# A change to a kernel

A Trainium2 kernel in raw Bass. Each change is traced through the code before it is run; then its result is given, and at the end why.

## The inputs

From the reference program:

~~~python
kernel_name = 'mk_adj_preln_d4_adj_64_9318b7'
~~~

The reference program's inputs, by name, type and shape:

~~~text
x: float32 [4096, 64]
adj: float32 [4096, 4096]
L0_gnn_t: float32 [1]
L1_gnn_W: float32 [2, 128, 64]
L2_gnn_weight: float32 [64, 64]
L2_gnn_bias: float32 [64]
L3_gnn_t: float32 [1]
L3_gnn_B: float32 [64, 64]
L3_gnn_W1: float32 [65, 256]
L3_gnn_b1: float32 [256]
L3_gnn_W2: float32 [256, 64]
L3_gnn_b2: float32 [64]
~~~

## The kernel

This version passes the check below. Parts that the changes do not touch are left out, as marked.

~~~python
from contextlib import ExitStack
import numpy as np
import concourse.bass as bass
from concourse import mybir
ALU = mybir.AluOpType
ACT = mybir.ActivationFunctionType
AX_X = mybir.AxisListType.X
F32 = mybir.dt.float32
F16 = mybir.dt.float16
BF16 = mybir.dt.bfloat16
U16 = mybir.dt.uint16
P = 128
N = 4096
D = 64
NT = N // P
W = 512
NC = N // W
TQ = 2
NQ = NT // TQ
BLK = TQ * W
EPS = 1e-5
PRO_GROUPS = 4
L0, L1A, L1B, L2, L3 = range(5)
SPLIT_SWEEPS = (L0, L1A, L1B, L3)
CACHED = tuple(range(0, NQ, 4))
RINGED = tuple(q for q in range(NQ) if q % 4)
NR = len(RINGED)
LAND = 8
LANDR = 6
RING = 4
SCALE = 4096.0
UNSCALE = 1.0 / (SCALE * SCALE)
NEIGH = 100
BIT = 128.0
L2_UNSCALE = 2.0 ** (127 - NEIGH) / SCALE
XW = 2 * D + 2
COLS = {}
# ... lines 38 to 42 left out
    _at += _n
NCOLS = _at
LN_STEPS = 5
EPI_LINKS = {L0: 4 + LN_STEPS, L1A: 0, L1B: LN_STEPS, L2: LN_STEPS, L3: LN_STEPS + 5}
def loaded(p):
    if p == L0:
        return list(range(NQ))
    return list(reversed(RINGED)) if p == L2 else list(RINGED)
def slot_use(p, s, q):
    first = q < LAND if p != L2 else q >= LAND
    return 2 * s + (0 if first else 1)
def split_no(p, c, q):
    if p == L0:
        return NQ * c + q
    before = {L1A: 0, L1B: 1, L3: 2}[p]
    return NQ * NC + NR * NC * before + NR * c + RINGED.index(q)
def ring_no(p, c, q):
    return NR * (NC * SPLIT_SWEEPS.index(p) + c) + RINGED.index(q)
def nat_no(p, c, i=0):
    return {L0: c, L1A: 8 + c, L1B: 16 + 2 * c + i, L2: 32 + 2 * c + i, L3: 48 + 2 * c + i}[p]
def tr_no(p, c, i=0):
    return {L1A: c, L1B: 8 + 2 * c + i, L2: 24 + c, L3: 32 + 3 * c + i}[p]
def row_no(p, c):
    return {L0: c, L1B: 8 + c, L2: 16 + c, L3: 24 + c}[p]
def ready_no(p, c):
    return {L0: 0, L2: NC}[p] + c
def h_no(p, c):
    return {L0: 0, L1B: NC, L2: 2 * NC, L3: 3 * NC}[p] + c
def x_no(p, c):
    return NC * p + c
def norm_no(p, c):
    return PRO_GROUPS + {L0: 0, L1B: NC, L2: 2 * NC, L3: 3 * NC}[p] + c
def link_base(p, c):
    return PROLOGUE_LINKS + sum(NC * EPI_LINKS[k] for k in range(p)) + EPI_LINKS[p] * c
PROLOGUE_LINKS = PRO_GROUPS * (LN_STEPS + 2)
STAGES = 8
LATE = range(8, 13)
HT_PE = {L0: None, L1A: None, L1B: 5, L2: 6, L3: 4}
HT_ACT = {L0: None, L1A: None, L1B: 6, L2: 7, L3: 5}
def stages_after(p, c, b, before, before2):
    found = []
    if p == L2 and isinstance(c, int) and c == 0:
        return found
    if p == L3 and isinstance(c, int) and c == 0:
        if b == 0:
            found += [(k, before2) for k in LATE]
        when = {0: 0, 1: 1, 2: 3, 3: 5, 4: 6, 5: 8, 6: 10, 7: 11, 8: 13}
        return found + [(k, before) for k, at in when.items() if at == b]
    if b % 2 and before:
        if before2 and before2[0] == p and STAGES + b // 2 in LATE:
            found.append((STAGES + b // 2, before2))
        found.append((b // 2, before))
    return found
def early_stages(p, c, before, before2):
    if p == L2 and isinstance(c, int) and c == 0:
        return [(k, before) for k in range(STAGES)]
    return []
def last_stages(before, before2):
    return [(k, before2) for k in LATE] + [(k, before) for k in (*range(STAGES), *LATE)]
def sweep_steps(eng, step, finish):
    for p in range(5):
        step(p, 0, 0, (p - 1, NC - 1, 1) if p else None, (p - 1, NC - 2, 0) if p else None)
        step(p, 1, 1, (p, 0, 0), None)
        with eng.Fori(2, NC - 1, 2) as c:
            step(p, c, 0, (p, c - 1, 1), (p, c - 2, 0))
            step(p, c + 1, 1, (p, c, 0), (p, c - 1, 1))
    finish((L3, NC - 1, 1), (L3, NC - 2, 0))
def gnn_kernel(nc, x_in, adj_in, wts_in, tri_in, out):
    x1_d = nc.dram_tensor("x1_rows", (P, NT * D), F32, kind="Internal").ap()
    x2_d = nc.dram_tensor("x2_rows", (P, NT * D), F32, kind="Internal").ap()
    x3_d = nc.dram_tensor("x3_rows", (P, NT * D), F32, kind="Internal").ap()
    rows_from = {L0: x_in, L1B: x1_d, L2: x2_d, L3: x3_d}
    rows_to = {L0: x1_d, L1B: x2_d, L2: x3_d, L3: out}
    with ExitStack() as ctx:
        def sb(name, shape, dt):
            return ctx.enter_context(nc.sbuf_tensor(name, shape, dt))
        def psum(name, shape, dt):
            return ctx.enter_context(nc.psum_tensor(name, shape, dt))
        def sem(name):
            return ctx.enter_context(nc.semaphore(name))
        cache = sb("cache", [P, NC * len(CACHED) * 2 * BLK], F16)
        ring = sb("ring", [P, RING, 2 * BLK], F16)
        land = sb("land", [P, LAND, BLK], F32)
        X = [sb(f"X{i}", [P, NT * XW], F16) for i in range(2)]
# ... lines 127 to 132 left out
        accBS = sb("accBS", [P, W], F32)
        natS = sb("natS", [P, 4 * (D + 1)], F32)
        xin = sb("xin", [P, 4 * D], F32)
        zS = sb("zS", [P, 4 * D], F32)
        tS = sb("tS", [P, 4 * D], F32)
        hS = sb("hS", [P, 4 * D], F32)
        rowsum = sb("rowsum", [P, NT], F32)
        st = sb("st", [P, 16], F32)
# ... lines 141 to 144 left out
        hbias = sb("hbias", [P, 2], F32)
        uS = ring[:, 0:2, :].rearrange("p a n -> p (a n)").bitcast(BF16)
        wS = ring[:, 2:4, :].rearrange("p a n -> p (a n)")
        hidS = land[:, 0, :]
        mS = land[:, 0, :].bitcast(BF16)
        yS = land[:, 4, 0:4 * D]
        x_all = cache[:, 15 * NT * P:16 * NT * P].bitcast(F32)
        pro = cache[:, 14 * NT * P:15 * NT * P].bitcast(F32)
        tri_f = cache[:, 13 * NT * P:14 * NT * P].bitcast(F32)
        accA = psum("accA", [P, 2, W], F32)
        spare = psum("spare", [P, 4, W], F32)
        nat = psum("nat", [P, W], F32)
        tr = psum("tr", [P, W], F32)
        landed = [sem(f"landed{i}") for i in range(LAND)]
        wts_in_s, tri_in_s, x_in_s = sem("wts_in"), sem("tri_in"), sem("x_in")
# ... lines 160 to 163 left out
        nat_done, nat_evac, nat_used = sem("nat_done"), sem("nat_evac"), sem("nat_used")
        tr_done, tr_evac = sem("tr_done"), sem("tr_evac")
# ... lines 166 to 174 left out
        u_ready = sem("u_ready")
        mask_ready = sem("mask_ready")
        tri_done = sem("tri_done")
        w_ready = sem("w_ready")
        w_used = sem("w_used")
        def wt(name, rows=P, lo=0, hi=None):
            a, b = COLS[name]
            return wts[0:rows, a + lo:(b if hi is None else a + hi)]
        def chunk_tiles(x, c, lo, n):
            v = x[:, bass.ds(c * (4 * XW), 4 * XW)].rearrange("p (t w) -> p t w", w=XW)
            return v[:, :, lo:lo + n]
        def tile(x, t, lo, n):
            return x[:, t * XW + lo:t * XW + lo + n]
        def cached(c, q, part, k=0, n=TQ):
            return cache[:, bass.ds(c * (len(CACHED) * 2 * BLK) + ((q // 4) * 2 + part) * BLK + k * W, n * W)]
        def ringed(r, part, k=0, n=TQ):
            return ring[:, r % RING, part * BLK + k * W:part * BLK + (k + n) * W]
        def rows4(t):
            return t[:, 0:4 * D].rearrange("p (t d) -> p t d", d=D)
        def spread(col):
            return col.rearrange("p (t o) -> p t o", o=1).to_broadcast([P, col.shape[1], D])
        def over_tiles(name):
            return wt(name).rearrange("p (o d) -> p o d", o=1).to_broadcast([P, 4, D])
        block = ctx.enter_context(nc.Block())
        @block.sync
        def _(sp):
            sp.dma_start(x_all, x_in).then_inc(x_in_s, 16)
            sp.dma_start(wts[:, :], wts_in).then_inc(wts_in_s, 16)
            sp.dma_start(tri_f[:, 0:2 * P], tri_in).then_inc(tri_in_s, 16)
            def step(p, c, par, before, before2):
                qs = loaded(p)
                for i, q in enumerate(qs):
                    if p == L0:
                        if i >= LAND:
                            sp.wait_ge(split_ready, split_no(p, c, q - LAND) + 1)
                        elif not (isinstance(c, int) and c == 0):
                            sp.wait_ge(split_ready, split_no(p, c - 1, q + LAND) + 1)
                    else:
                        if i >= LANDR:
                            pp, pc, pq = p, c, qs[i - LANDR]
                        elif isinstance(c, int) and c == 0:
                            pp, pc = p - 1, NC - 1
                            pq = [b for b in loaded(pp) if b % LAND == q % LAND][-1]
                        else:
                            pp, pc, pq = p, c - 1, qs[i + LANDR]
                        if pp == L2:
                            sp.wait_ge(mask_ready, NQ * pc + NQ - pq)
                        else:
                            sp.wait_ge(split_ready, split_no(pp, pc, pq) + 1)
                    sp.dma_start(land[:, q % LAND, :], adj_in[bass.ds(c * (NQ * P) + q * P, P), :])\
                        .then_inc(landed[q % LAND], 16)
            sweep_steps(sp, step, lambda before, before2: None)
        @block.gpsimd
        def _(pool):
            def inverse_root(number, ntile):
                pool.wait_ge(var_ready, number + 1)
                nc.gpsimd.tensor_tensor(rstd[:, 0:ntile], var[:, 0:ntile], power[:, 0:ntile], ALU.pow)\
                    .then_inc(rstd_ready, 1)
            def split_rows(p, c):
                nxt = X[(p + 1) % 2]
                hi, lo = chunk_tiles(nxt, c, 2, D), chunk_tiles(nxt, c, 2 + D, D)
                if p == L0:
                    pool.wait_ge(h_ready, h_no(p, c) + 1)
                    v = rows4(hS)
                elif p == L1A:
                    pool.wait_ge(x_ready, PRO_GROUPS + x_no(p, c))
                    pool.wait_ge(nat_evac, nat_no(p, c, 0) + 1)
                    nc.gpsimd.tensor_tensor(yS[:, :], natS[:, 0:4 * D], scale[:, 0:1].to_broadcast([P, 4 * D]), ALU.mult)\
                        .then_inc(nat_used, 1)
                    pool.wait_ge(nat_used, nat_no(p, c, 0) + 1)
                    v = rows4(yS)
                else:
                    pool.wait_ge(nat_evac, nat_no(p, c, 1) + 1)
                    v = rows4(natS)
                nc.gpsimd.tensor_copy(hi, v).then_inc(hi_rows, 1)
                pool.wait_ge(hi_rows, x_no(p, c) + 1)
                nc.gpsimd.tensor_tensor(lo, v, hi, ALU.subtract)\
                    .then_inc(x_ready if p in (L0, L1A) else nat_used, 1)
            def epilogue(e):
                p, c, par = e
                if p != L1A:
                    inverse_root(norm_no(p, c), 4)
                if p != L3:
                    split_rows(p, c)
            def step(p, c, par, before, before2):
                if before:
                    epilogue(before)
            nc.gpsimd.memset(power[:, :], -0.5).then_inc(power_ready, 1)
            nc.gpsimd.memset(scale[:, :], SCALE).then_inc(power_ready, 1)
            pool.wait_ge(power_ready, 2)
            for g in range(PRO_GROUPS):
                inverse_root(g, 8)
            sweep_steps(pool, step, lambda before, before2: epilogue(before))
        @block.scalar
        def _(act):
            def xin_read(p, c):
                if p == L0:
                    act.wait_ge(rows_used, c + 1)
                else:
                    act.wait_ge(nat_used, nat_no(p, c, 0) + 1)
            def epilogue(at, e):
                p, c, par = e
                if at == 0 and p in rows_from:
                    if not (isinstance(c, int) and c == 0):
                        xin_read(p, c - 1)
                    elif p != L0:
                        xin_read({L1B: L0, L2: L1B, L3: L2}[p], NC - 1)
                    act.dma_start(xin[:, :], rows_from[p][:, bass.ds(c * (4 * D), 4 * D)]).then_inc(rows_in, 16)
                if at == (0 if p == L2 else 1):
                    if p == L2:
                        act.wait_ge(w_used, 16 * (c + 1))
                    else:
                        act.wait_ge(ring_done, ring_no(p, c, NQ - 1) + 1)
                    if not (isinstance(c, int) and c == 0 and p == L0):
                        act.wait_ge(nat_done, nat_no(p, c, 0))
                    nc.scalar.activation(accS[:, :], accA[:, par, :], ACT.Copy,
                                         scale=L2_UNSCALE if p == L2 else UNSCALE).then_inc(acc_evac, 1)
                    if p == L0:
                        nc.scalar.activation(accBS[0:D + 2, :], spare[0:D + 2, par, :], ACT.Copy, scale=UNSCALE)\
                            .then_inc(accb_evac, 1)
                    if p in (L1A, L1B):
                        act.wait_ge(tr_done, tr_no(p, c, 0) + 1)
                        nc.scalar.activation(accBS[:, :], tr[:, 0:W // 2].bitcast(F16), ACT.Copy, scale=1.0 / SCALE)\
                            .then_inc(tr_evac, 1)
                if at == (2 if p == L2 else 3):
                    n = nat_no(p, c, 0)
                    act.wait_ge(nat_done, n + 1)
                    if not (isinstance(n, int) and n == 0):
                        act.wait_ge(nat_used, n)
                    width = 4 * (D + 1) if p == L0 else 4 * D
                    nc.scalar.activation(natS[:, 0:width], nat[:, 0:width],
                                         ACT.Tanh if p in (L1A, L1B) else ACT.Copy).then_inc(nat_evac, 1)
                if at == HT_ACT[p]:
                    i = 1 if p == L1B else 0
                    act.wait_ge(tr_done, tr_no(p, c, i) + 1)
                    nc.scalar.activation(accBS[0:D, :], tr[0:D, :], ACT.Copy).then_inc(tr_evac, 1)
                if at == {L1B: 7, L2: 8}.get(p):
                    n = nat_no(p, c, 1)
                    act.wait_ge(nat_done, n + 1)
                    act.wait_ge(nat_used, n)
                    nc.scalar.activation(natS[:, 0:4 * D], nat[:, 0:4 * D], ACT.Copy, scale=SCALE)\
                        .then_inc(nat_evac, 1)
                if p == L3 and at in (6, 7):
                    h = at - 6
                    act.wait_ge(tr_done, tr_no(p, c, 1 + h) + 1)
                    nc.scalar.activation(hidS[:, h * W:(h + 1) * W], tr[:, :], ACT.Tanh, bias=hbias[:, h:h + 1])\
                        .then_inc(tr_evac, 1)
                if p == L3 and at == 10:
                    n = nat_no(p, c, 1)
                    act.wait_ge(nat_done, n + 1)
                    act.wait_ge(nat_used, n)
                    nc.scalar.activation(natS[:, 0:4 * D], nat[:, 0:4 * D], ACT.Copy).then_inc(nat_evac, 1)
                if at == (12 if p == L3 else 7) and p in rows_to:
                    if p == L1B:
                        act.wait_ge(nat_used, nat_no(p, c, 0) + 1)
                    elif p == L3:
                        act.wait_ge(nat_used, nat_no(p, c, 1) + 1)
                    else:
                        act.wait_ge(rows_ready, ready_no(p, c) + 1)
                    act.dma_start(rows_to[p][:, bass.ds(c * (4 * D), 4 * D)], zS[:, :]).then_inc(rows_out, 16)
            def main(p, c, par, b):
                if p == L2:
                    pair = b
                    act.wait_ge(tri_done, 16 * c + pair + 1)
                    if pair >= 4 or not (isinstance(c, int) and c == 0):
                        act.wait_ge(w_used, 16 * c + pair - 3)
                    k = pair % 2
                    nc.scalar.activation(wS[:, (pair % 4) * 2 * W:(pair % 4 + 1) * 2 * W].bitcast(U16),
                                         spare[:, 2 * k:2 * k + 2, :].rearrange("p a b -> p (a b)"), ACT.Relu)\
                        .then_inc(w_ready, 1)
                    return
                q = b
                if q not in loaded(p):
                    return
                s = NC * p + c
                act.wait_ge(landed[q % LAND], (slot_use(p, s, q) + 1) * 16)
                if p == L0 and q in CACHED:
                    hi = cached(c, q, 0)
                else:
                    n = ring_no(p, c, q)
                    if not (isinstance(n, int) and n < RING):
                        act.wait_ge(ring_done, n - RING + 1)
                    if p == L3 and isinstance(c, int) and c == 0 and q == RINGED[2]:
                        act.wait_ge(w_used, 16 * NC)
                    hi = ringed(RINGED.index(q), 0)
                nc.scalar.activation(hi, land[:, q % LAND, :], ACT.Copy, scale=SCALE).then_inc(hi_ready, 1)
            def step(p, c, par, before, before2):
                for k, e in early_stages(p, c, before, before2):
                    epilogue(k, e)
                for b in range(NQ):
                    main(p, c, par, b)
                    for k, e in stages_after(p, c, b, before, before2):
                        epilogue(k, e)
            def finish(before, before2):
                for k, e in last_stages(before, before2):
                    epilogue(k, e)
                act.wait_ge(rows_out, 16 * 4 * NC)
            act.wait_ge(const_ready, 1)
            sweep_steps(act, step, finish)
        @block.vector
        def _(dve):
            class Links:
                def __init__(self, base):
                    self.base, self.n = base, 0
                def wait(self):
                    dve.wait_ge(link, self.base + self.n)
# ... lines 381 to 390 left out
            def variance(L, s0, ntile):
                L(nc.vector.tensor_reduce(st[:, 8:8 + ntile], s0.rearrange("p (t d) -> p t d", d=D), AX_X, ALU.add))
                nc.vector.tensor_scalar(var[:, 0:ntile], st[:, 8:8 + ntile], D * EPS, None, ALU.add)\
                    .then_inc(var_ready, 1)
            def norm_relu(L, t, h, ntile, number, scale):
                tv = t.rearrange("p (t d) -> p t d", d=D)
                dve.wait_ge(rstd_ready, number + 1)
                L(nc.vector.tensor_tensor(tv, tv, spread(rstd[:, 0:ntile]), ALU.mult))
                return nc.vector.tensor_scalar(h, t, 0.0, scale * float(np.sqrt(D)), ALU.max, ALU.mult)
            links = {}
            def epilogue(at, e):
                p, c, par = e
                if at == 0:
                    links[0] = Links(link_base(p, c))
                L = links[0]
                n0 = nat_no(p, c, 0)
# ... lines 407 to 409 left out
                def sums_in():
                    dve.wait_ge(nat_evac, n0 + 1)
                def rows_in_sbuf():
                    dve.wait_ge(rows_in, (k + 1) * 16)
                def rows_written():
                    if not (isinstance(k, int) and k == 0):
                        dve.wait_ge(rows_out, k * 16)
# ... lines 417 to 445 left out
                elif p in (L1B, L2):
                    at = at - 1 if p == L2 else at
                    if at == 3:
# ... lines 449 to 454 left out
                        if p == L2:
                            nc.vector.tensor_tensor(rows4(zS), rows4(tS), over_tiles("bias"), ALU.add)\
                                .then_inc(rows_ready, 1)
                            dve.wait_ge(rows_ready, ready_no(p, c) + 1)
                        centre(L, zS[:, :], tS[:, :], hS[:, :], 4)
                    if at == 4:
                        variance(L, hS[:, :], 4)
                    if at == 5:
                        norm_relu(L, tS[:, :], hS[:, :], 4, norm_no(p, c), 1.0).then_inc(h_ready, 1)
                else:
                    if at == 1:
                        rows_in_sbuf()
                        dve.wait_ge(tr_evac, tr_no(p, c, 0))
                        centre(L, xin[:, :], tS[:, :], hS[:, :], 4)
                    if at == 2:
                        variance(L, hS[:, :], 4)
                    if at == 3:
                        norm_relu(L, tS[:, :], hS[:, :], 4, norm_no(p, c), 1.0).then_inc(h_ready, 1)
                    if at == 4:
                        here = X[L3 % 2]
                        L(nc.vector.tensor_scalar(st[:, 0:4], rowsum[:, bass.ds(c * 4, 4)], -1.0 / SCALE, None,
                                                  ALU.mult))
                        L(nc.vector.tensor_tensor(rows4(tS), chunk_tiles(here, c, 2, D),
                                                  chunk_tiles(here, c, 2 + D, D), ALU.add))
                        L(nc.vector.tensor_tensor(rows4(yS), rows4(tS), spread(st[:, 0:4]), ALU.mult))
                        sums_in()
                        nc.vector.tensor_tensor(tS[:, :], xin[:, :], natS[:, 0:4 * D], ALU.add).then_inc(nat_used, 1)
                        dve.wait_ge(nat_used, n0 + 1)
                        L(nc.vector.tensor_tensor(tS[:, :], tS[:, :], yS[:, :], ALU.add))
                        L(nc.vector.tensor_tensor(rows4(yS), rows4(tS), over_tiles("b2"), ALU.add))
                    if at == 11:
                        rows_written()
                        dve.wait_ge(nat_evac, nat_no(p, c, 1) + 1)
                        nc.vector.tensor_tensor(zS[:, :], yS[:, :], natS[:, 0:4 * D], ALU.add).then_inc(nat_used, 1)
            def mask(c, b):
                q = NQ - 1 - b
                if q not in CACHED:
                    dve.wait_ge(landed[q % LAND], (slot_use(L2, NC * L2 + c, q) + 1) * 16)
                def src(i):
                    k = TQ - 1 - i
                    return cached(c, q, 0, k, 1) if q in CACHED else land[:, q % LAND, k * W:(k + 1) * W]
                if b == 0 and not (isinstance(c, int) and c == 0):
                    dve.wait_ge(tri_done, 16 * c - 3)
                for i in range(TQ):
                    out = uS[:, 0:W] if b == 0 and i == 0 else mS[:, (b % 2) * BLK + i * W:(b % 2) * BLK + (i + 1) * W]
                    last = nc.vector.tensor_scalar(out, src(i), 0.0, None, ALU.not_equal)
                    if b == 0 and i == 0:
                        last.then_inc(u_ready, 1)
                last.then_inc(mask_ready, 1)
            def main(p, c, par, b):
                if p == L2:
                    if b == 0:
                        mask(c, 0)
                    for i in range(TQ):
                        t = TQ * b + i
                        if i == 0 or b == 0:
                            dve.wait_ge(mask_ready, NQ * c + b + 1)
                        if t:
                            u = uS[:, (t % 8) * W:(t % 8 + 1) * W]
                            prev = uS[:, ((t - 1) % 8) * W:((t - 1) % 8 + 1) * W]
                            if t >= 8 or not (isinstance(c, int) and c == 0):
                                dve.wait_ge(tri_done, 16 * c + (t - 7) // 2 + 1)
                            dve.wait_ge(u_ready, NT * c + t)
                            nc.vector.tensor_tensor(u, mS[:, (b % 2) * BLK + i * W:(b % 2) * BLK + (i + 1) * W], prev,
                                                    ALU.add).then_inc(u_ready, 1)
                        if i == 0 and b < NQ - 1:
                            mask(c, b + 1)
                    return
                q = b
                if q not in loaded(p):
                    return
                n = split_no(p, c, q)
                dve.wait_ge(hi_ready, n + 1)
                if p == L0 and q in CACHED:
                    hi, lo = cached(c, q, 0), cached(c, q, 1)
                else:
                    hi, lo = ringed(RINGED.index(q), 0), ringed(RINGED.index(q), 1)
                nc.vector.scalar_tensor_tensor(out=lo, in0=land[:, q % LAND, :], scalar=SCALE, in1=hi,
                                               op0=ALU.mult, op1=ALU.subtract).then_inc(split_ready, 1)
            def step(p, c, par, before, before2):
                first = p == L0 and isinstance(c, int) and c == 0
                for k, e in early_stages(p, c, before, before2):
                    epilogue(k, e)
                for b in range(NQ):
                    if first and b % 4 == 0:
                        prologue_group(b // 4)
                    main(p, c, par, b)
                    for k, e in stages_after(p, c, b, before, before2):
                        epilogue(k, e)
            def finish(before, before2):
                for k, e in last_stages(before, before2):
                    epilogue(k, e)
            def prologue_group(g):
                L = Links(g * (LN_STEPS + 2))
# ... lines 549 to 572 left out
        def _(pe):
            def nat_free(n):
                if not (isinstance(n, int) and n == 0):
                    pe.wait_ge(nat_evac, n)
            def tr_free(n):
                if not (isinstance(n, int) and n == 0):
                    pe.wait_ge(tr_evac, n)
            def acc_ordinal(p, c):
                return NC * p + c
            def epilogue(at, e):
                p, c, par = e
                if at == 0 and p in (L1A, L1B):
# ... lines 585 to 587 left out
                    for j in range(4):
                        last = nc.tensor.transpose(tr[:, j * D:(j + 1) * D].bitcast(F16),
                                                   x[:, bass.ds(c * (4 * XW) + j * XW + 2, 2 * D)], ident16[:, :])
                    last.then_inc(tr_done, 1)
                if at == 1:
                    n = nat_no(p, c, 0)
                    nat_free(n)
                    pe.wait_ge(acc_evac, acc_ordinal(p, c) + 1)
                    if p == L0:
                        pe.wait_ge(accb_evac, c + 1)
                        for j in range(4):
                            o = nat[:, j * (D + 1):(j + 1) * (D + 1)]
# ... lines 600 to 610 left out
                    else:
                        for j in range(4):
                            last = nc.tensor.matmul(nat[:, j * D:(j + 1) * D], accS[:, j * P:(j + 1) * P],
                                                    wt("joinA", P, 0, D), start=True, stop=True)
                    last.then_inc(nat_done, 1)
                if at == HT_PE[p]:
                    n = tr_no(p, c, 1 if p == L1B else 0)
                    tr_free(n)
                    pe.wait_ge(h_ready, h_no(p, c) + 1)
                    for j in range(4):
                        last = nc.tensor.matmul(tr[0:D, j * P:(j + 1) * P], hS[:, j * D:(j + 1) * D], wt("ident"),
                                                start=True, stop=True)
                    last.then_inc(tr_done, 1)
                if at == {L1B: 6, L2: 8}.get(p):
                    n = nat_no(p, c, 1)
                    nat_free(n)
                    pe.wait_ge(tr_evac, tr_no(p, c, 1 if p == L1B else 0) + 1)
                    w = wt("l2w" if p == L1B else "bT", D)
                    for j in range(4):
                        last = nc.tensor.matmul(nat[:, j * D:(j + 1) * D], accBS[0:D, j * P:(j + 1) * P], w,
                                                start=True, stop=True)
                    last.then_inc(nat_done, 1)
                if at in (5, 6) and p == L3:
                    h = at - 5
                    n = tr_no(p, c, 1 + h)
                    tr_free(n)
                    nc.tensor.matmul(tr[:, :], wt("w1", D, h * P, (h + 1) * P), accBS[0:D, :], start=True, stop=True)\
                        .then_inc(tr_done, 1)
                if at == 8 and p == L3:
                    n = nat_no(p, c, 1)
                    nat_free(n)
                    pe.wait_ge(tr_evac, tr_no(p, c, 2) + 1)
                    for j in range(4):
                        for h in range(2):
                            last = nc.tensor.matmul(nat[:, j * D:(j + 1) * D],
                                                    hidS[:, h * W + j * P:h * W + (j + 1) * P],
                                                    wt("w2", P, h * D, (h + 1) * D), start=(h == 0), stop=(h == 1))
                    last.then_inc(nat_done, 1)
            def main(p, c, par, b, before):
                x = X[p % 2]
                if p == L2:
                    pair = b
                    triangle(c, pair)
                    if pair >= 2:
                        weigh(c, par, pair - 2)
                    elif before[0] == L2:
                        weigh(before[1], before[2], 14 + pair)
                    return
                q = b
                inring = q in RINGED
                if q in loaded(p):
                    pe.wait_ge(split_ready, split_no(p, c, q) + 1)
                if isinstance(c, int) and c == 0 and q % 2 == 0:
                    if p == L3:
                        pe.wait_ge(nat_used, nat_no(L2, q // 2, 1) + 1)
                    else:
                        pe.wait_ge(x_ready, q // 4 + 1 if p == L0 else PRO_GROUPS + x_no(p - 1, q // 2) + 1)
                for k in range(TQ):
                    t = TQ * q + k
                    first, end = t == 0, t == NT - 1
                    if inring:
                        hi, lo = (ringed(RINGED.index(q), part, k, 1) for part in range(2))
                    else:
                        hi, lo = (cached(c, q, part, k, 1) for part in range(2))
                    acc = accA[:, par, :]
                    both = tile(x, t, 2, 2 * D)
                    nc.tensor.matmul(acc, both, hi, start=first, stop=end and p == L0)
                    if p == L0:
                        accb = spare[0:D + 2, par, :]
                        nc.tensor.matmul(accb, tile(x, t, 0, D + 2), lo, start=first, stop=False)
                        last = nc.tensor.matmul(accb, ones16[:, :], hi, start=False, stop=end)
                    else:
                        last = nc.tensor.matmul(acc, both, lo, start=False, stop=end)
                if inring:
                    last.then_inc(ring_done, 1)
# ... lines 686 to 706 left out
            def step(p, c, par, before, before2):
                for k, e in early_stages(p, c, before, before2):
                    epilogue(k, e)
                if p == L2 and isinstance(c, int) and c == 0:
                    pe.wait_ge(nat_used, nat_no(L1B, NC - 1, 1) + 1)
                s = NC * p + c
                if not (isinstance(c, int) and c < 2 and p == L0):
                    pe.wait_ge(acc_evac, s - 1)
                    if p == L0:
                        pe.wait_ge(accb_evac, s - 1)
                if p == L3 and isinstance(c, int) and c == 0:
                    for pair in (14, 15):
                        weigh(before[1], before[2], pair)
                for b in range(NQ):
                    main(p, c, par, b, before)
                    for k, e in stages_after(p, c, b, before, before2):
                        epilogue(k, e)
            def finish(before, before2):
                for k, e in last_stages(before, before2):
                    epilogue(k, e)
            pe.wait_ge(const_ready, 1)
            sweep_steps(pe, step, finish)
def kernel(x, adj, L0_gnn_t, L1_gnn_W, L2_gnn_weight, L2_gnn_bias, L3_gnn_t, L3_gnn_B, L3_gnn_W1,
# ... lines 730 to 732 left out
    def host(a):
        return np.asarray(a)
# ... lines 735 to 769 left out
    args = [nc.dram_tensor(n, a.shape, mybir.dt.from_np(a.dtype), kind="ExternalInput").ap()
            for n, a in arrays.items()]
    out = nc.dram_tensor("out_rows", (P, NT * D), F32, kind="ExternalOutput").ap()
# ... lines 773 to 777 left out
~~~

## The check

Each version is built for the chip and then run in the instruction-level simulator with its race detector on. The run must end, and the outputs must be finite and agree with the reference within bounds. A version can fail by a data race, a semaphore race, a deadlock, NaN or inf, wrong values, a read of memory that it has not written, or a refusal by the build. The simulator fills memory that was never written with NaN and refuses most reads of bytes that still belong to an earlier tile. The race detector takes semaphore waits and drains, with what follows from them, as order. Queue order serves between TensorE's matmuls and transposes, except in the row-tile case below; on another engine it does not order a compute instruction's write after an earlier compute instruction's read, whatever the distance. It also counts as data races, when nothing orders them, two engines on one PSUM bank and 32-partition quadrant, reads included; two matmuls from different row tiles of one tiling mode into one bank and quadrant; and two Pool instructions in which different Q7 cores both read or both write the same 16 partitions, the cores being counted from each operand's start partition. A wait on an engine's compute instruction covers its earlier compute instructions. Most reads of SBUF or PSUM bytes last written under another tensor's name are refused, padding included.

## Change 1, to the kernel above

~~~diff
--- before.py
+++ after.py
@@ -43,7 +43,7 @@
     _at += _n
 NCOLS = _at
 LN_STEPS = 5
-EPI_LINKS = {L0: 4 + LN_STEPS, L1A: 0, L1B: LN_STEPS, L2: LN_STEPS, L3: LN_STEPS + 5}
+EPI_LINKS = {L0: 4 + LN_STEPS, L1A: 0, L1B: LN_STEPS, L2: LN_STEPS, L3: LN_STEPS + 4}
 def loaded(p):
     if p == L0:
         return list(range(NQ))
@@ -59,9 +59,9 @@
 def ring_no(p, c, q):
     return NR * (NC * SPLIT_SWEEPS.index(p) + c) + RINGED.index(q)
 def nat_no(p, c, i=0):
-    return {L0: c, L1A: 8 + c, L1B: 16 + 2 * c + i, L2: 32 + 2 * c + i, L3: 48 + 2 * c + i}[p]
+    return {L0: c, L1A: 8 + c, L1B: 16 + 2 * c + i, L2: 32 + 2 * c + i, L3: 48 + c}[p]
 def tr_no(p, c, i=0):
-    return {L1A: c, L1B: 8 + 2 * c + i, L2: 24 + c, L3: 32 + 3 * c + i}[p]
+    return {L1A: c, L1B: 8 + 2 * c + i, L2: 24 + c, L3: 32 + c}[p]
 def row_no(p, c):
     return {L0: c, L1B: 8 + c, L2: 16 + c, L3: 24 + c}[p]
 def ready_no(p, c):
@@ -76,20 +76,33 @@
     return PROLOGUE_LINKS + sum(NC * EPI_LINKS[k] for k in range(p)) + EPI_LINKS[p] * c
 PROLOGUE_LINKS = PRO_GROUPS * (LN_STEPS + 2)
 STAGES = 8
-LATE = range(8, 13)
-HT_PE = {L0: None, L1A: None, L1B: 5, L2: 6, L3: 4}
-HT_ACT = {L0: None, L1A: None, L1B: 6, L2: 7, L3: 5}
-def stages_after(p, c, b, before, before2):
+LATE = (8,)
+HT_PE = {L1B: 5, L2: 6}
+HT_ACT = {L1B: 6, L2: 7}
+ROW_STAGES = {"rows": 0, "centre": 2, "variance": 3, "norm": 5, "transpose": 6, "side": 7, "transposed": 8,
+              "hidden": 9, "tanh0": 11, "tanh1": 12, "intra": 13, "add": 15}
+ROW_STAGES_0 = {"variance": 0, "norm": 1, "transpose": 2, "side": 2, "transposed": 3, "hidden": 4, "tanh0": 5,
+                "tanh1": 6, "intra": 7, "add": 8}
+ROW_STAGES_1 = {"rows": 3, "centre": 5, "variance": 6, "norm": 7, "transpose": 8, "side": 8, "transposed": 9,
+                "hidden": 10, "tanh0": 12, "tanh1": 13, "intra": 14, "add": 15}
+SUM_STAGES = {"sums": 3, "summed": 6, "result": 9, "store": 11}
+def stages_after(p, c, par, b, before, before2):
+    def at_block(stages, e):
+        return [(k, e) for k, at in stages.items() if at == b]
+    if p == L2 and isinstance(c, int) and c == 0:
+        return []
+    if p == L3 and isinstance(c, int) and c == 0:
+        found = [(k, before2) for k in LATE] if b == 0 else []
+        found += at_block({0: 0, 1: 1, 2: 3, 3: 5, 4: 6, 5: 8, 6: 10, 7: 11, 8: 13}, before)
+        return found + at_block({"rows": 14, "centre": 15}, (p, c, par))
+    if p == L3:
+        found = at_block(SUM_STAGES, before)
+        if isinstance(c, int) and c == 1:
+            return found + at_block(ROW_STAGES_0, before) + at_block(ROW_STAGES_1, (p, c, par))
+        return found + at_block(ROW_STAGES, (p, c, par))
     found = []
-    if p == L2 and isinstance(c, int) and c == 0:
-        return found
-    if p == L3 and isinstance(c, int) and c == 0:
-        if b == 0:
-            found += [(k, before2) for k in LATE]
-        when = {0: 0, 1: 1, 2: 3, 3: 5, 4: 6, 5: 8, 6: 10, 7: 11, 8: 13}
-        return found + [(k, before) for k, at in when.items() if at == b]
     if b % 2 and before:
-        if before2 and before2[0] == p and STAGES + b // 2 in LATE:
+        if before2 and p == L2 and STAGES + b // 2 in LATE:
             found.append((STAGES + b // 2, before2))
         found.append((b // 2, before))
     return found
@@ -98,7 +111,7 @@
         return [(k, before) for k in range(STAGES)]
     return []
 def last_stages(before, before2):
-    return [(k, before2) for k in LATE] + [(k, before) for k in (*range(STAGES), *LATE)]
+    return [(k, before) for k in SUM_STAGES]
 def sweep_steps(eng, step, finish):
     for p in range(5):
         step(p, 0, 0, (p - 1, NC - 1, 1) if p else None, (p - 1, NC - 2, 0) if p else None)
@@ -148,11 +161,13 @@
         hidS = land[:, 0, :]
         mS = land[:, 0, :].bitcast(BF16)
         yS = land[:, 4, 0:4 * D]
+        sideS = land[:, 4, :]
         x_all = cache[:, 15 * NT * P:16 * NT * P].bitcast(F32)
         pro = cache[:, 14 * NT * P:15 * NT * P].bitcast(F32)
         tri_f = cache[:, 13 * NT * P:14 * NT * P].bitcast(F32)
         accA = psum("accA", [P, 2, W], F32)
         spare = psum("spare", [P, 4, W], F32)
+        intra_p, hidden_p = spare[:, 0, 0:4 * D], spare[:, 2:4, :]
         nat = psum("nat", [P, W], F32)
         tr = psum("tr", [P, W], F32)
         landed = [sem(f"landed{i}") for i in range(LAND)]
@@ -177,6 +192,9 @@
         tri_done = sem("tri_done")
         w_ready = sem("w_ready")
         w_used = sem("w_used")
+        side_ready = sem("side_ready")
+        hidden_done, hidden_ready = sem("hidden_done"), sem("hidden_ready")
+        intra_done, intra_used = sem("intra_done"), sem("intra_used")
         def wt(name, rows=P, lo=0, hi=None):
             a, b = COLS[name]
             return wts[0:rows, a + lo:(b if hi is None else a + hi)]
@@ -218,7 +236,7 @@
                         else:
                             pp, pc, pq = p, c - 1, qs[i + LANDR]
                         if pp == L2:
-                            sp.wait_ge(mask_ready, NQ * pc + NQ - pq)
+                            sp.wait_ge(mask_ready, (NT - 1) * (pc + 1) - TQ * pq)
                         else:
                             sp.wait_ge(split_ready, split_no(pp, pc, pq) + 1)
                     sp.dma_start(land[:, q % LAND, :], adj_in[bass.ds(c * (NQ * P) + q * P, P), :])\
@@ -254,33 +272,38 @@
                 p, c, par = e
                 if p != L1A:
                     inverse_root(norm_no(p, c), 4)
-                if p != L3:
-                    split_rows(p, c)
+                split_rows(p, c)
             def step(p, c, par, before, before2):
-                if before:
+                if p == L3 and isinstance(c, int) and c == 1:
+                    inverse_root(norm_no(p, 0), 4)
+                elif before and before[0] != L3:
                     epilogue(before)
+                if p == L3 and not (isinstance(c, int) and c == 0):
+                    inverse_root(norm_no(p, c), 4)
             nc.gpsimd.memset(power[:, :], -0.5).then_inc(power_ready, 1)
             nc.gpsimd.memset(scale[:, :], SCALE).then_inc(power_ready, 1)
             pool.wait_ge(power_ready, 2)
             for g in range(PRO_GROUPS):
                 inverse_root(g, 8)
-            sweep_steps(pool, step, lambda before, before2: epilogue(before))
+            sweep_steps(pool, step, lambda before, before2: None)
         @block.scalar
         def _(act):
             def xin_read(p, c):
                 if p == L0:
                     act.wait_ge(rows_used, c + 1)
+                elif p == L3:
+                    act.wait_ge(side_ready, c + 1)
                 else:
                     act.wait_ge(nat_used, nat_no(p, c, 0) + 1)
             def epilogue(at, e):
                 p, c, par = e
-                if at == 0 and p in rows_from:
+                if at == ("rows" if p == L3 else 0) and p in rows_from:
                     if not (isinstance(c, int) and c == 0):
                         xin_read(p, c - 1)
                     elif p != L0:
                         xin_read({L1B: L0, L2: L1B, L3: L2}[p], NC - 1)
                     act.dma_start(xin[:, :], rows_from[p][:, bass.ds(c * (4 * D), 4 * D)]).then_inc(rows_in, 16)
-                if at == (0 if p == L2 else 1):
+                if at == {L2: 0, L3: "sums"}.get(p, 1):
                     if p == L2:
                         act.wait_ge(w_used, 16 * (c + 1))
                     else:
@@ -296,7 +319,7 @@
                         act.wait_ge(tr_done, tr_no(p, c, 0) + 1)
                         nc.scalar.activation(accBS[:, :], tr[:, 0:W // 2].bitcast(F16), ACT.Copy, scale=1.0 / SCALE)\
                             .then_inc(tr_evac, 1)
-                if at == (2 if p == L2 else 3):
+                if at == {L2: 2, L3: "summed"}.get(p, 3):
                     n = nat_no(p, c, 0)
                     act.wait_ge(nat_done, n + 1)
                     if not (isinstance(n, int) and n == 0):
@@ -304,7 +327,7 @@
                     width = 4 * (D + 1) if p == L0 else 4 * D
                     nc.scalar.activation(natS[:, 0:width], nat[:, 0:width],
                                          ACT.Tanh if p in (L1A, L1B) else ACT.Copy).then_inc(nat_evac, 1)
-                if at == HT_ACT[p]:
+                if at == ("transposed" if p == L3 else HT_ACT.get(p, None)):
                     i = 1 if p == L1B else 0
                     act.wait_ge(tr_done, tr_no(p, c, i) + 1)
                     nc.scalar.activation(accBS[0:D, :], tr[0:D, :], ACT.Copy).then_inc(tr_evac, 1)
@@ -314,21 +337,16 @@
                     act.wait_ge(nat_used, n)
                     nc.scalar.activation(natS[:, 0:4 * D], nat[:, 0:4 * D], ACT.Copy, scale=SCALE)\
                         .then_inc(nat_evac, 1)
-                if p == L3 and at in (6, 7):
-                    h = at - 6
-                    act.wait_ge(tr_done, tr_no(p, c, 1 + h) + 1)
-                    nc.scalar.activation(hidS[:, h * W:(h + 1) * W], tr[:, :], ACT.Tanh, bias=hbias[:, h:h + 1])\
-                        .then_inc(tr_evac, 1)
-                if p == L3 and at == 10:
-                    n = nat_no(p, c, 1)
-                    act.wait_ge(nat_done, n + 1)
-                    act.wait_ge(nat_used, n)
-                    nc.scalar.activation(natS[:, 0:4 * D], nat[:, 0:4 * D], ACT.Copy).then_inc(nat_evac, 1)
-                if at == (12 if p == L3 else 7) and p in rows_to:
-                    if p == L1B:
+                if p == L3 and at in ("tanh0", "tanh1"):
+                    h = int(at[-1])
+                    act.wait_ge(hidden_done, c + 1)
+                    if h == 0 and not (isinstance(c, int) and c == 0):
+                        act.wait_ge(intra_done, c)
+                    nc.scalar.activation(hidS[:, h * W:(h + 1) * W], hidden_p[:, h, :], ACT.Tanh,
+                                         bias=hbias[:, h:h + 1]).then_inc(hidden_ready, 1)
+                if at == ("store" if p == L3 else 7) and p in rows_to:
+                    if p in (L1B, L3):
                         act.wait_ge(nat_used, nat_no(p, c, 0) + 1)
-                    elif p == L3:
-                        act.wait_ge(nat_used, nat_no(p, c, 1) + 1)
                     else:
                         act.wait_ge(rows_ready, ready_no(p, c) + 1)
                     act.dma_start(rows_to[p][:, bass.ds(c * (4 * D), 4 * D)], zS[:, :]).then_inc(rows_out, 16)
@@ -363,7 +381,7 @@
                     epilogue(k, e)
                 for b in range(NQ):
                     main(p, c, par, b)
-                    for k, e in stages_after(p, c, b, before, before2):
+                    for k, e in stages_after(p, c, par, b, before, before2):
                         epilogue(k, e)
             def finish(before, before2):
                 for k, e in last_stages(before, before2):
@@ -400,7 +418,7 @@
             links = {}
             def epilogue(at, e):
                 p, c, par = e
-                if at == 0:
+                if at in (0, "centre"):
                     links[0] = Links(link_base(p, c))
                 L = links[0]
                 n0 = nat_no(p, c, 0)
@@ -462,54 +480,54 @@
                     if at == 5:
                         norm_relu(L, tS[:, :], hS[:, :], 4, norm_no(p, c), 1.0).then_inc(h_ready, 1)
                 else:
-                    if at == 1:
+                    side = sideS[:, par * 4 * D:(par + 1) * 4 * D]
+                    if at == "centre":
                         rows_in_sbuf()
                         dve.wait_ge(tr_evac, tr_no(p, c, 0))
                         centre(L, xin[:, :], tS[:, :], hS[:, :], 4)
-                    if at == 2:
+                    if at == "variance":
                         variance(L, hS[:, :], 4)
-                    if at == 3:
+                    if at == "norm":
                         norm_relu(L, tS[:, :], hS[:, :], 4, norm_no(p, c), 1.0).then_inc(h_ready, 1)
-                    if at == 4:
+                    if at == "side":
                         here = X[L3 % 2]
                         L(nc.vector.tensor_scalar(st[:, 0:4], rowsum[:, bass.ds(c * 4, 4)], -1.0 / SCALE, None,
                                                   ALU.mult))
                         L(nc.vector.tensor_tensor(rows4(tS), chunk_tiles(here, c, 2, D),
                                                   chunk_tiles(here, c, 2 + D, D), ALU.add))
-                        L(nc.vector.tensor_tensor(rows4(yS), rows4(tS), spread(st[:, 0:4]), ALU.mult))
+                        L(nc.vector.tensor_tensor(rows4(side), rows4(tS), spread(st[:, 0:4]), ALU.mult))
+                        L(nc.vector.tensor_tensor(tS[:, :], xin[:, :], side, ALU.add))
+                        nc.vector.tensor_tensor(rows4(side), rows4(tS), over_tiles("b2"), ALU.add)\
+                            .then_inc(side_ready, 1)
+                    if at == "add":
+                        dve.wait_ge(intra_done, c + 1)
+                        dve.wait_ge(side_ready, c + 1)
+                        nc.vector.tensor_tensor(side, side, intra_p, ALU.add).then_inc(intra_used, 1)
+                    if at == "result":
                         sums_in()
-                        nc.vector.tensor_tensor(tS[:, :], xin[:, :], natS[:, 0:4 * D], ALU.add).then_inc(nat_used, 1)
-                        dve.wait_ge(nat_used, n0 + 1)
-                        L(nc.vector.tensor_tensor(tS[:, :], tS[:, :], yS[:, :], ALU.add))
-                        L(nc.vector.tensor_tensor(rows4(yS), rows4(tS), over_tiles("b2"), ALU.add))
-                    if at == 11:
                         rows_written()
-                        dve.wait_ge(nat_evac, nat_no(p, c, 1) + 1)
-                        nc.vector.tensor_tensor(zS[:, :], yS[:, :], natS[:, 0:4 * D], ALU.add).then_inc(nat_used, 1)
-            def mask(c, b):
+                        dve.wait_ge(intra_used, c + 1)
+                        nc.vector.tensor_tensor(zS[:, :], side, natS[:, 0:4 * D], ALU.add).then_inc(nat_used, 1)
+            def mask(c, b, halves):
                 q = NQ - 1 - b
-                if q not in CACHED:
-                    dve.wait_ge(landed[q % LAND], (slot_use(L2, NC * L2 + c, q) + 1) * 16)
-                def src(i):
+                for i in halves:
+                    if q not in CACHED and i == 0:
+                        dve.wait_ge(landed[q % LAND], (slot_use(L2, NC * L2 + c, q) + 1) * 16)
+                    if b == 0 and i == 0 and not (isinstance(c, int) and c == 0):
+                        dve.wait_ge(tri_done, 16 * c - 3)
                     k = TQ - 1 - i
-                    return cached(c, q, 0, k, 1) if q in CACHED else land[:, q % LAND, k * W:(k + 1) * W]
-                if b == 0 and not (isinstance(c, int) and c == 0):
-                    dve.wait_ge(tri_done, 16 * c - 3)
-                for i in range(TQ):
+                    src = cached(c, q, 0, k, 1) if q in CACHED else land[:, q % LAND, k * W:(k + 1) * W]
                     out = uS[:, 0:W] if b == 0 and i == 0 else mS[:, (b % 2) * BLK + i * W:(b % 2) * BLK + (i + 1) * W]
-                    last = nc.vector.tensor_scalar(out, src(i), 0.0, None, ALU.not_equal)
-                    if b == 0 and i == 0:
-                        last.then_inc(u_ready, 1)
-                last.then_inc(mask_ready, 1)
+                    nc.vector.tensor_scalar(out, src, 0.0, None, ALU.not_equal)\
+                        .then_inc(u_ready if b == 0 and i == 0 else mask_ready, 1)
             def main(p, c, par, b):
                 if p == L2:
                     if b == 0:
-                        mask(c, 0)
+                        mask(c, 0, (0, 1))
                     for i in range(TQ):
                         t = TQ * b + i
-                        if i == 0 or b == 0:
-                            dve.wait_ge(mask_ready, NQ * c + b + 1)
                         if t:
+                            dve.wait_ge(mask_ready, (NT - 1) * c + t)
                             u = uS[:, (t % 8) * W:(t % 8 + 1) * W]
                             prev = uS[:, ((t - 1) % 8) * W:((t - 1) % 8 + 1) * W]
                             if t >= 8 or not (isinstance(c, int) and c == 0):
@@ -517,8 +535,8 @@
                             dve.wait_ge(u_ready, NT * c + t)
                             nc.vector.tensor_tensor(u, mS[:, (b % 2) * BLK + i * W:(b % 2) * BLK + (i + 1) * W], prev,
                                                     ALU.add).then_inc(u_ready, 1)
-                        if i == 0 and b < NQ - 1:
-                            mask(c, b + 1)
+                        if b < NQ - 1:
+                            mask(c, b + 1, (i,))
                     return
                 q = b
                 if q not in loaded(p):
@@ -539,7 +557,7 @@
                     if first and b % 4 == 0:
                         prologue_group(b // 4)
                     main(p, c, par, b)
-                    for k, e in stages_after(p, c, b, before, before2):
+                    for k, e in stages_after(p, c, par, b, before, before2):
                         epilogue(k, e)
             def finish(before, before2):
                 for k, e in last_stages(before, before2):
@@ -589,7 +607,7 @@
                         last = nc.tensor.transpose(tr[:, j * D:(j + 1) * D].bitcast(F16),
                                                    x[:, bass.ds(c * (4 * XW) + j * XW + 2, 2 * D)], ident16[:, :])
                     last.then_inc(tr_done, 1)
-                if at == 1:
+                if at == ("sums" if p == L3 else 1):
                     n = nat_no(p, c, 0)
                     nat_free(n)
                     pe.wait_ge(acc_evac, acc_ordinal(p, c) + 1)
@@ -613,7 +631,7 @@
                             last = nc.tensor.matmul(nat[:, j * D:(j + 1) * D], accS[:, j * P:(j + 1) * P],
                                                     wt("joinA", P, 0, D), start=True, stop=True)
                     last.then_inc(nat_done, 1)
-                if at == HT_PE[p]:
+                if at == ("transpose" if p == L3 else HT_PE.get(p, None)):
                     n = tr_no(p, c, 1 if p == L1B else 0)
                     tr_free(n)
                     pe.wait_ge(h_ready, h_no(p, c) + 1)
@@ -630,22 +648,24 @@
                         last = nc.tensor.matmul(nat[:, j * D:(j + 1) * D], accBS[0:D, j * P:(j + 1) * P], w,
                                                 start=True, stop=True)
                     last.then_inc(nat_done, 1)
-                if at in (5, 6) and p == L3:
-                    h = at - 5
-                    n = tr_no(p, c, 1 + h)
-                    tr_free(n)
-                    nc.tensor.matmul(tr[:, :], wt("w1", D, h * P, (h + 1) * P), accBS[0:D, :], start=True, stop=True)\
-                        .then_inc(tr_done, 1)
-                if at == 8 and p == L3:
-                    n = nat_no(p, c, 1)
-                    nat_free(n)
-                    pe.wait_ge(tr_evac, tr_no(p, c, 2) + 1)
+                if at == "hidden":
+                    pe.wait_ge(tr_evac, tr_no(p, c, 0) + 1)
+                    if not (isinstance(c, int) and c == 0):
+                        pe.wait_ge(hidden_ready, 2 * c)
+                    for h in range(2):
+                        last = nc.tensor.matmul(hidden_p[:, h, :], wt("w1", D, h * P, (h + 1) * P), accBS[0:D, :],
+                                                start=True, stop=True)
+                    last.then_inc(hidden_done, 1)
+                if at == "intra":
+                    pe.wait_ge(hidden_ready, 2 * c + 2)
+                    if not (isinstance(c, int) and c == 0):
+                        pe.wait_ge(intra_used, c)
                     for j in range(4):
                         for h in range(2):
-                            last = nc.tensor.matmul(nat[:, j * D:(j + 1) * D],
+                            last = nc.tensor.matmul(intra_p[:, j * D:(j + 1) * D],
                                                     hidS[:, h * W + j * P:h * W + (j + 1) * P],
                                                     wt("w2", P, h * D, (h + 1) * D), start=(h == 0), stop=(h == 1))
-                    last.then_inc(nat_done, 1)
+                    last.then_inc(intra_done, 1)
             def main(p, c, par, b, before):
                 x = X[p % 2]
                 if p == L2:
@@ -719,7 +739,7 @@
                         weigh(before[1], before[2], pair)
                 for b in range(NQ):
                     main(p, c, par, b, before)
-                    for k, e in stages_after(p, c, b, before, before2):
+                    for k, e in stages_after(p, c, par, b, before, before2):
                         epilogue(k, e)
             def finish(before, before2):
                 for k, e in last_stages(before, before2):
~~~

### Trace

1. The diff in order.
- `EPI_LINKS[L3]` +5 becomes +4. `nat_no(L3)` becomes 48+c, `tr_no(L3)` 32+c.
- Stage tables for L3 become named dicts; `LATE` shrinks to (8,); `stages_after` gains `par`; `last_stages` runs `SUM_STAGES` only.
- `sideS` is `land[:, 4, :]`; `intra_p` is spare bank 0, `hidden_p` spare banks 2 and 3; five new semaphores.
- SP waits on a new `mask_ready` count. Pool reorders `inverse_root` for L3.
- ACT: rows, sums, summed, transposed, tanh, store are renamed; `xin_read` uses `side_ready`.
- DVE: L3 row work is split from sum work; `mask` is emitted by halves.
- PE: hidden and intra matmuls move from tr/nat to spare.

2. Semaphore numbering. nat: L2 chunk 7 part 1 is 32+15=47, so L3 starts at 48, one each for `nat_done` (sums), `nat_evac` (summed), `nat_used` (result). tr: L2 ends at 31, L3 starts at 32, one transpose and one evacuation each. Links: `variance` and `norm_relu` hold one L each, leaving three of LN_STEPS=5 to `centre` (body left out). Side has four L calls (st, tS, side, tS) and its last op increments `side_ready`. 5+4=9 matches. The old version had 5 in stage 4, so the same LN_STEPS fits.

3. Stage coverage. Step (L3,0): L2 chunk 6 stage 8 at b0, L2 chunk 7 stages 0..8 at b0..13, then rows(0) at b14, centre(0) at b15. Step 1: sums stages of 0, `ROW_STAGES_0` on chunk 0, `ROW_STAGES_1` on chunk 1. Loop trips: rows of c and sums of c-1. Finish: sums of 7; its rows ran in step 7. For L2, `before2` is used only in the loop, giving stage 8 of c-2 at b1, chunks 0..5. Nothing is dropped: stage 8 and above did no printed work for L0, L1A, L1B.

4. Is `links[0]` right when chunks interleave? Step 1: variance(0) b0, norm(0) b1, side(0) b2, then centre(1) b5 resets it. At b8 `add`(0) uses no L, and side(1) has base 1. L2 chunk 7's last linked DVE work is at stage 6 (b10), before centre(0). Closed.

5. Pool. Step (L3,0): epilogue of L2 chunk 7. Step 1: numbers for chunk 0, then 1. Loop: c. Each waits `var_ready` number+1; none is skipped or doubled, and `split_rows` never runs for L3. var is rewritten only after `rstd_ready`, rstd only after a linked multiply.

6. Mask counts. Chunk c, b=0: half 0 increments `u_ready`, half 1 `mask_ready`; the other 15 blocks give 30, so 31 = NT-1. t=1 waits 31c+1, t=2 waits 31c+2, t=31 waits 31c+31: each is exactly its own half. SP for block pq needs half t=31-2pq, thus 31pc+31-2pq, which is `(NT - 1) * (pc + 1) - TQ * pq`. For pq=15: 31pc+1, its last half. Right.

7. Does a half overwrite mS still being read? Middle trip: half 0 of b+1 follows u(2b), which waited for u(2b-1), and the old reader was u(2b-2). Half 1 follows u(2b+1), which waited for u(2b); old reader u(2b-1). First trip of c>0: half 0 of block 1 follows t=0, with no new wait; its old reader is u(30) of c-1, and u(31) waited `u_ready` for 31, which is u(30) complete. Half 1 of block 1 has old reader u(31); u(1) waited `mask_ready` 31c+1, an instruction issued after u(31), so the wait covers it. `mask(c,0)` half 1 has old reader u(29), covered too. uS slot 0: `tri_done` 16c-3 covers pair 12 (t=24,25) as before. The `landed` wait at i==0 also precedes half 1. Closed.

8. xin and x3. rows(0) waits `nat_used` 47, the DVE add of L2 chunk 7, at DVE b6. rows(c) waits `side_ready` c, whose instruction follows the last xin read. Is x3 chunk 7 landed before rows(7)? result(0) waits `rows_out` 24*16 in DVE step 1, and `side_ready` 7 comes later on DVE. Chunk 0's store is covered by `rows_written` for later L2 chunks, before the `nat_used` 47 add if the hidden lines call it there. zS is guarded by the same `rows_written`. Centre(0) needs `tr_evac` 32, reached on ACT at b11.

9. Side buffers. Parity halves are 256 floats each of slot 4; slots 0 and 4 receive no loads in L3 because q%8 in {0,4} means a cached block. side(c+2) overwrites what result(c) read in step c+1 b9: centre(c+2)'s linked waits come after result(c) and cover it. Centre(c+1) overwriting tS read by the last side op: `rows_in` of c+1 was issued after `side_ready` c+1. `add` waits both `side_ready` and `intra_done`; result waits `intra_used`. X[0] reads at side(0): norm waited `rstd_ready` from a Pool instruction issued after `split_rows` of L2 chunk 7, so every Pool write is covered.

10. PSUM. hidden(c) waits `hidden_ready` 2c, both tanh reads of c-1; tanh waits `hidden_done` c+1. intra(c) waits `intra_used` c; DVE add waits `intra_done` c+1, with one PSUM input. Each hidden output is 512 fp32, one bank. Intra groups in bank 0 are closed before the next start; start clears bits, not data, as the Trainium skill's PSUM page states. L2's ACT reads of spare: weigh consumes wS in PE step (L3,0), its body left out, and reads ACT's output, so its wait must precede. In addition ACT's later `tr_evac` and `hidden_ready` increments follow those reads. For hidden(0), `tr_evac` 33 covers them.

11. accBS: transposed(c) waits `tr_done` of a transpose issued after hidden(c-1); a PE wait covers earlier ones. hidS: tanh0 waits `intra_done` c; for c=0, the DVE mask reads of land slot 0 are behind the L2 chain. `sums` on ACT does not write accBS in L3.

12. Deadlock, step 1: DVE b0 variance, pool, b1 norm, PE b2 transpose, ACT b3 transposed then rows(1) (side(0) DVE b2), PE b4 hidden, ACT b5/b6, PE b7 intra, DVE b8 add, b9 result (ACT b6 summed, PE b3 sums). Chunk 1: centre 5, norm 7, transpose 8, transposed 9, hidden 10, tanh 12/13, intra 14, add 15. Loop: 2,3,5,6,8,9,11,12,13,15. Every wait points to an equal or earlier block, in an order where the producer's own main work does not need the waiter; ring depth 4 leaves slack. For equal block b3, ACT sums precedes PE sums. No cycle.

13. Weighing: no count disagrees and each reuse has a wait. The riskiest access is the unwaited half mask at t=0 into mS buffer 1, closed by u(31)'s `dve.wait_ge(u_ready, NT * c + t)`; next is the side buffer reuse, closed by the link waits. Remaining doubt lies in left-out bodies. Forecast: it passes.

Verdict before the run: it passes the check (chance of passing: 88 in 100).

### Result

The version passed the check.

## Why change 1 passed

A near version deadlocked:

~~~text
DeadlockException: Deadlock detected!
simulate(): machine quiescent with 29 timeline(s) still parked — deadlock:
  core 0 I-10241: parked on SemWait { wait: SyncWait { sync_type: semaphore, id: 112, ant_name: Some("split_ready"), wait_mode: sem_ge_reg, wait_value: None, wait_reg: Some("SP_tmp_1432") }, receive_overhead_ns: 0 }
  core 0 I-2003: parked on SemWait { wait: SyncWait { sync_type: semaphore, id: 130, ant_name: Some("var_ready"), wait_mode: sem_ge_reg, wait_value: None, wait_reg: Some("Pool_tmp_2000") }, receive_overhead_ns: 35 }
[cut]
~~~

From that version to this one:

~~~diff
--- before.py
+++ after.py
@@ -83,8 +83,8 @@
               "hidden": 9, "tanh0": 11, "tanh1": 12, "intra": 13, "add": 15}
 ROW_STAGES_0 = {"variance": 0, "norm": 1, "transpose": 2, "side": 2, "transposed": 3, "hidden": 4, "tanh0": 5,
-                "tanh1": 6, "intra": 7, "add": 9}
+                "tanh1": 6, "intra": 7, "add": 8}
 ROW_STAGES_1 = {"rows": 3, "centre": 5, "variance": 6, "norm": 7, "transpose": 8, "side": 8, "transposed": 9,
                 "hidden": 10, "tanh0": 12, "tanh1": 13, "intra": 14, "add": 15}
-SUM_STAGES = {"sums": 3, "summed": 6, "result": 8, "store": 10}
+SUM_STAGES = {"sums": 3, "summed": 6, "result": 9, "store": 11}
 def stages_after(p, c, par, b, before, before2):
     def at_block(stages, e):
~~~

The easiest place to break was the L3 step for chunk 1. Chunk 0's remaining row stages run there from `ROW_STAGES_0`, while `SUM_STAGES` runs for the same chunk on the same engine. `result` executes `dve.wait_ge(intra_used, c + 1)`, and only the VectorE instruction of `add` increments `intra_used`. So `add` must be issued first. In this version it is, with `"add": 8` ahead of `"result": 9`. Later chunks have `"add": 15` in their own step, one step before their `result`.

In the near version, `"result": 8` stood before `"add": 9`. At block 8 VectorE waited for `intra_used` 1, and the only instruction that could raise it came later in its own stream. The rule is in the code: a wait placed ahead of its sole producer on one in-order queue never ends.

The message fits. `SP` is parked on `split_ready`, which VectorE raises in the L3 `main`. `Pool` is parked on `var_ready`; this is likely chunk 2, since `variance` of chunk 1 stands at block 6. The printed part does not show the VectorE wait itself, but the stage tables settle it: the differing lines only move `add`, `result` and `store`, and they put `result` before its sole producer. A chip run of either version is not run.

The trace in hindsight. The forecast was right. Step 12 decided it, listing "b8 add, b9 result" and so placing the producer before the wait; step 9 had named that wait, "result waits `intra_used`". Step 12 places both on the DVE, but neither step says that sharing one queue is what makes their order critical, and step 13 ranked the half mask as riskiest instead. Recounted: 31 mask increments per chunk, nine L3 links where the old version had ten, `nat` 48 and `tr` 32 as the first L3 numbers. Step 2 rested on the unseen `centre`, step 8 on hidden lines for `rows_written`, and step 10 on `weigh`. The pass settles these under the simulator only.

To carry over. When a software-pipelined epilogue is spread over a block table, check for each first, second and steady step that an engine's wait is issued after the increment it needs whenever that same engine supplies it.
